# A change to a kernel

A Trainium2 kernel in raw Bass. Each change is traced through the code before it is run; then its result is given, and at the end why.

## The inputs

From the reference program:

~~~python
kernel_name = 'mk_sandwich_d1_jaxref_r2_9c4913'
~~~

The reference program's inputs, by name, type and shape:

~~~text
L0_attn_x: float32 [4, 2048, 512]
L0_attn_Wq: float32 [512, 512]
L0_attn_Wk: float32 [512, 512]
L0_attn_Wv: float32 [512, 512]
L0_attn_Wg: float32 [512, 512]
L0_attn_Wb: float32 [512, 512]
L0_attn_Wa: float32 [16, 512]
L0_attn_dt_bias: float32 [16]
L0_attn_A_log: float32 [16]
L0_attn_norm_w: float32 [32]
L0_attn_Wo: float32 [512, 512]
L0_attn_bo: float32 [512]
L0_ffn_col_emb: float32 [16, 512]
L0_ffn_gate_w1: float32 [512, 256]
L0_ffn_gate_b1: float32 [256]
L0_ffn_gate_w2: float32 [256, 16]
L0_ffn_gate_b2: float32 [16]
L0_ffn_W_cols: float32 [16, 512, 128]
L0_ffn_b_cols: float32 [16, 128]
L0_ffn_proj_w: float32 [2048, 512]
L0_ffn_proj_b: float32 [512]
L0_ffn_ln_g: float32 [512]
L0_ffn_ln_b: float32 [512]
~~~

## The kernel

This version passes the check below. Parts that the changes do not touch are left out, as marked.

~~~python
import math
from contextlib import ExitStack
import concourse.bass as bass
from concourse import mybir
F32 = mybir.dt.float32
I32 = mybir.dt.int32
U32 = mybir.dt.uint32
ALU = mybir.AluOpType
ACT = mybir.ActivationFunctionType
AX = mybir.AxisListType
B, L, D = 4, 2048, 512
H, DH = 16, 32
P = 128
KD = D // P
HP = P // DH
T = 128
NT = L // T
C = DH
NC = T // C
CS = C // 2
G = KD * B
NP = 5
E, N = 16, 128
HID = 256
ROWS = B * L
XSW = D + 4
SHARE = ROWS + 2 * P
PADROW = E // 2 * SHARE
NM = ROWS // P + E - 1
NEG = -1.0e30
WID = [CS - 1 - s for s in range(CS - 1)]
PACKS = [(0, 1, 14), (2, 3, 10), (4, 5, 6), (7, 8, 9, 11, 12, 13)]
ORDER = [s for pack in PACKS for s in pack]
OFF = [G * sum(WID[s] for s in ORDER[:ORDER.index(t)]) for t in range(CS - 1)]
NPAIR = G * sum(WID)
NW = 3
class Chain:
    def __init__(self, eng, sem):
        self.eng, self.sem, self.n = eng, sem, 0
    def __call__(self, ins, behind=0):
        self.n += 1
        ins.then_inc(self.sem, 1)
        self.eng.wait_ge(self.sem, self.n - behind)
    def restart(self):
        self.eng.sem_inc(self.sem, -self.n)
        self.n = 0
def sandwich_kernel(nc, x, w_in, wa, dt_bias, a_log, norm_w, wo, bo, col_emb, gw1, gb1, gw2, gb2,
                    w_cols, b_cols, proj_w, proj_b, ln_g, ln_b,
                    c_sq, c_sel, c_mask, c_iota, c_pad, c_tok, c_row, c_col, out, xs_dram):
    with ExitStack() as ctx:
        def sb(name, shape, dt=F32):
            return ctx.enter_context(nc.sbuf_tensor(name, shape, dt))
        def ps(name, shape):
            return ctx.enter_context(nc.psum_tensor(name, shape, F32))
        def sem(name):
            return ctx.enter_context(nc.semaphore(name))
        squares = sb("squares", [P, 5, P])
        ident, blk1, ucum, ustrict, ones = (squares[:, i, :] for i in range(5))
        sel = sb("sel", [P, C, P])
# ... lines 60 to 73 left out
        ce_s = sb("ce_s", [E, 4])
        eps5 = sb("eps5", [P, 1])
        eps6 = sb("eps6", [P, 1])
        lnq = sb("lnq", [P, 1])
        ln3 = sb("ln3", [P, 1])
        xt = sb("xt", [P, B, D])
        xn = sb("xn", [P, B, D])
        xT = sb("xT", [P, KD, B * T])
        stats = sb("stats", [P, B, 6])
        mv = sb("mv", [P, B, 2])
        ve = sb("ve", [P, B])
        rstd = sb("rstd", [P, B])
        nt1 = sb("nt1", [P, B])
# ... lines 87 to 102 left out
        S = sb("S", [P, G, DH])
# ... lines 104 to 113 left out
        kqd_flat = kqd[:].rearrange("p g c a t -> p (g c a t)")
# ... lines 115 to 118 left out
        A = [A0[:]] + [xt_flat[:, n * G * 2 * C:(n + 1) * G * 2 * C].rearrange("p (g a t) -> p g a t", g=G, a=2)
# ... lines 120 to 135 left out
        junk = qraw0
        tb2 = kq_flat[:, 0:E * P].rearrange("p (e m) -> p e m", e=E)
        tb3 = kq_flat[:, E * P:2 * E * P].rearrange("p (e m) -> p e m", e=E)
        w_flat = w_sb[:].rearrange("p k n -> p (k n)")
        wc = w_flat[:, 0:D].rearrange("p (k n) -> p k n", k=KD)
        pw = w_flat[:, D:2 * D]
        xsT = w_flat[:, 2 * D:3 * D].rearrange("p (k t) -> p k t", k=KD)
        ya, z = w_flat[:, 3 * D:4 * D], w_flat[:, 4 * D:5 * D]
        pb_sb, lg_sb, lb_sb = (w_flat[:, n * D:(n + 1) * D] for n in (5, 6, 7))
        xs = w_flat[:, 8 * D:8 * D + XSW]
        pad = w_flat[:, 10 * D:10 * D + XSW]
        hm = w_flat[:, 12 * D:12 * D + P]
        tb = sb("tb", [P, 10, E])
        krow = sb("krow", [P, P])
        col = sb("col", [P, 5, E])
        tab = sb("tab", [P, 2, P], I32)
        cnt = sb("cnt", [P, E], I32)
        toki = sb("toki", [P, 1], I32)
        bc = sb("bc", [P, 1])
        mst = sb("mst", [P, 6])
        mmv = sb("mmv", [P, 2])
        ms = sb("ms", [P, 4])
        work = [ps(f"work{i}", [P, 512]) for i in range(NW)]
        kkq = ps("kkq", [P, G, 2, C])
        uk = ps("uk", [P, G, C])
        uq = ps("uq", [P, G, C])
        su = ps("su", [P, G, DH])
        loaded = sem("loaded")
        dve_step, act_step, pool_step = sem("dve_step"), sem("act_step"), sem("pool_step")
        names = """x_loaded xt_free xres_loaded dec_free var_ready rstd_raw norm_ready xn_ready
            work_full_a work_full_v z_ready la_e_ready la_l_ready la_ready lax_ready g_copied gT_ready diff_ready
            dec_ready eg_ready q_sq_ready q_r_ready kq_ready_v kq_ready_g kq_ready_p qraw_free beta_ready gate_ready v_ready sil_ready
            kkq_full kkq_free A_ready kt_ready kd_ready pr_copied pr_ready pairs_free
            uk_full uq_free corr_full delT_ready S_ready S_ready_p su_full Sd_ready
            o_full o_sq_ready o_copied o_r_ready ctx_raw ctx_ready y_ready zn_ready x1_ready xf_ready
            h_ready ss_ready lg_ready sig_ready d_ready e_ready oh_ready rank_full slot_ready scat_done store_done x1_free
            ce_sq ce_r ce_n ce_T base_ready setup_v setup_a setup_p table_ready
            m_xs m_wc m_t m_xsT m_h m_hm m_y m_v m_r m_z m_free m_wfree m_add m_pad m_s dec_seen
            silu_free v_free
            """.split()
        s = {n: sem(n) for n in names}
        work_free = [sem(f"work{i}_free") for i in range(NW)]
        block = ctx.enter_context(nc.Block())
        x_v = x.rearrange("b (i t) d -> i t b d", t=T)
        out_v = out.rearrange("b (i t) d -> i t b d", t=T)
        out_rows = out.rearrange("b l d -> (b l) d")
# ... lines 182 to 192 left out
        ALL = 16 * len(loads)
        @block.sync
        def _(sp):
            for dst, src in loads:
                sp.dma_start(dst, src).then_inc(loaded, 16)
            with sp.Fori(0, NT) as i:
                sp.wait_ge(s["xt_free"], 1)
                sp.sem_inc(s["xt_free"], -1)
                sp.dma_start(xt[:], x_v[bass.ds(i, 1)].rearrange("i t b d -> (i t) b d")).then_inc(s["x_loaded"], 16)
                sp.wait_ge(s["x1_free"], 1)
                sp.sem_inc(s["x1_free"], -1)
                sp.dma_start(x1, x_v[bass.ds(i, 1)].rearrange("i t b d -> (i t) b d")).then_inc(s["xres_loaded"], 16)
                sp.wait_ge(s["x1_ready"], 1)
                sp.sem_inc(s["x1_ready"], -1)
                sp.dma_start(out_v[bass.ds(i, 1)].rearrange("i t b d -> (i t) b d"), x1).then_inc(s["store_done"], 16)
                sp.wait_ge(s["store_done"], 16)
                sp.sem_inc(s["store_done"], -16)
                sp.sem_inc(s["dec_free"], 1)
            sp.wait_ge(s["table_ready"], 1)
            sp.sem_inc(s["table_ready"], -1)
            for dst, src in ((pad, c_pad), (pb_sb, proj_b.partition_broadcast(P)), (lg_sb, ln_g.partition_broadcast(P)),
                             (lb_sb, ln_b.partition_broadcast(P))):
                sp.dma_start(dst, src).then_inc(s["m_pad"], 16)
            sp.wait_ge(s["m_pad"], 64)
            sp.sem_inc(s["m_pad"], -64)
            for e in range(E):
                behind = nc.sync.value_load(cnt[0:1, e:e + 1], min_val=0, max_val=PADROW)
                sp.dma_start(xs_dram[bass.ds(behind, P)], pad).then_inc(s["m_pad"], 16)
            sp.dma_start(xs_dram[PADROW:PADROW + P], pad).then_inc(s["m_pad"], 16)
            sp.wait_ge(s["m_pad"], 16 * (E + 1))
            sp.sem_inc(s["m_pad"], -(16 * (E + 1)))
            sp.wait_ge(s["scat_done"], 16 * B * NT)
            with sp.Fori(0, NM) as m:
                e_m = nc.sync.value_load(tab[0:1, 0, bass.ds(m, 1)], min_val=0, max_val=E - 1)
                r_m = nc.sync.value_load(tab[0:1, 1, bass.ds(m, 1)], min_val=0, max_val=PADROW)
                sp.wait_ge(s["m_wfree"], 1)
                sp.sem_inc(s["m_wfree"], -1)
                sp.dma_start(wc, w_cols[bass.ds(e_m, 1)].rearrange("e (k p) n -> p (e k) n", p=P)).then_inc(s["m_wc"], 16)
                sp.dma_start(bc[:], b_cols[bass.ds(e_m, 1)].rearrange("e n o -> (e n) o")).then_inc(s["m_wc"], 16)
                sp.dma_start(pw, proj_w[bass.ds(e_m, 1)].rearrange("e n d -> (e n) d")).then_inc(s["m_wc"], 16)
                sp.wait_ge(s["m_free"], 1)
                sp.sem_inc(s["m_free"], -1)
                sp.dma_start(xs, xs_dram[bass.ds(r_m, P)]).then_inc(s["m_xs"], 16)
        @block.tensor
        def _(pe):
            def into_work(k):
                pe.wait_ge(work_free[k % NW], 1)
                pe.sem_inc(work_free[k % NW], -1)
                return work[k % NW]
            pe.wait_ge(loaded, ALL)
            pe.wait_ge(s["ce_n"], 1)
            pe.sem_inc(s["ce_n"], -1)
            for k in range(KD):
                mm = pe.transpose(work[0][:, k * E:(k + 1) * E], ce[:, k * P:(k + 1) * P], ident[0:E, 0:E])
            mm.then_inc(s["ce_T"], 1)
            with pe.Fori(0, NT):
                k = 0
                pe.wait_ge(s["xn_ready"], B)
                pe.sem_inc(s["xn_ready"], -B)
                for f in range(KD):
# ... lines 253 to 266 left out
                def project(j, hg):
                    w = into_work(k)
                    for f in range(KD):
                        mm = pe.matmul(w[:], w_sb[:, f, j * D + hg * P:j * D + (hg + 1) * P], xT[:, f, :],
                                       start=(f == 0), stop=(f == KD - 1))
                    mm.then_inc(s["work_full_a"], 1)
# ... lines 273 to 286 left out
                for n in range(2 * KD + 1):
# ... lines 288 to 290 left out
                    if n > 0:
                        pe.wait_ge(s["q_sq_ready"], 1)
                        pe.sem_inc(s["q_sq_ready"], -1)
                        w = into_work(k)
                        pe.matmul(w[:], blk1, qsq[(n - 1) % 2], start=True, stop=True).then_inc(s["work_full_a"], 1)
                        k += 1
                def key_products(c):
                    pe.wait_ge(s["kkq_free"], 1)
                    pe.sem_inc(s["kkq_free"], -1)
                    for g in range(G):
                        for h in range(HP):
                            q = slice(DH * h, DH * h + DH)
                            mm = pe.matmul(kkq[q, g], kq[q, g, c, 0, :], kq[q, g, c].rearrange("p a t -> p (a t)"),
                                           start=True, stop=True)
                    mm.then_inc(s["kkq_full"], 1)
# ... lines 306 to 318 left out
                def outputs_of_chunk(c):
                    for g in range(G):
                        for h in range(HP):
                            q = slice(DH * h, DH * h + DH)
                            mm = pe.matmul(uq[q, g, :], delT[c % 2][q, g, :], A[c % 3][q, g, 1, :],
                                           start=False, stop=True, skip_group_check=True)
                    mm.then_inc(s["o_full"], 1)
# ... lines 326 to 382 left out
                for hg in range(KD):
                    pe.wait_ge(s["o_sq_ready"], 1)
                    pe.sem_inc(s["o_sq_ready"], -1)
                    w = into_work(k)
                    pe.matmul(w[:], blk1, qsq[hg % 2], start=True, stop=True).then_inc(s["work_full_a"], 1)
                    k += 1
                pe.wait_ge(s["ctx_ready"], KD)
# ... lines 390 to 436 left out
                                   skip_group_check=True)
                mm.then_inc(s["work_full_v"], 1)
                k += 1
            with pe.Fori(0, NM):
                pe.wait_ge(s["m_xs"], 16)
                pe.sem_inc(s["m_xs"], -16)
                pe.wait_ge(work_free[0], 1)
                pe.sem_inc(work_free[0], -1)
                for f in range(KD):
                    mm = pe.transpose(work[0][:, f * P:(f + 1) * P], xs[:, f * P:(f + 1) * P], ident)
                mm.then_inc(s["m_t"], 1)
                pe.wait_ge(s["m_xsT"], 1)
                pe.sem_inc(s["m_xsT"], -1)
                pe.wait_ge(s["m_wc"], 48)
                pe.sem_inc(s["m_wc"], -48)
                pe.wait_ge(work_free[1], 1)
                pe.sem_inc(work_free[1], -1)
                for f in range(KD):
                    mm = pe.matmul(work[1][:, 0:P], wc[:, f, :], xsT[:, f, :], start=(f == 0), stop=(f == KD - 1))
                mm.then_inc(s["m_h"], 1)
                pe.wait_ge(s["m_hm"], 1)
                pe.sem_inc(s["m_hm"], -1)
                pe.wait_ge(work_free[2], 1)
                pe.sem_inc(work_free[2], -1)
                pe.matmul(work[2][:], hm, pw, start=True, stop=True).then_inc(s["m_y"], 1)
        @block.scalar
        def _(act):
            link = Chain(act, act_step)
            def rsqrt(dst, src, scale=1.0, bias=None, out_bias=None):
                link(nc.scalar.activation(dst, src, ACT.Ln, scale=scale, **({} if bias is None else {"bias": bias})))
                return nc.scalar.activation(dst, dst, ACT.Exp, scale=-0.5,
                                            **({} if out_bias is None else {"bias": out_bias}))
            def load_ln_exp():
                nc.scalar.preload_act_table_set("natural_log_exp_and_others")
            act.wait_ge(loaded, ALL)
            load_ln_exp()
            act.wait_ge(s["setup_v"], 1)
            act.sem_inc(s["setup_v"], -1)
            link(nc.scalar.activation(neg_a[:], neg_a[:], ACT.Exp))
            act.sem_inc(s["setup_a"], 1)
            link(nc.scalar.activation(junk[0:E, :], ce, ACT.Square, accum_out=ce_s[:, 0:1]))
            act.sem_inc(s["ce_sq"], 1)
            act.wait_ge(s["ce_r"], 1)
            act.sem_inc(s["ce_r"], -1)
            rsqrt(ce_s[:, 2:3], ce_s[:, 1:2], scale=1e6, out_bias=ln3[0:E, :]).then_inc(s["ce_sq"], 1)
            link.restart()
            with act.Fori(0, NT):
                k = 0
                load_ln_exp()
                def norm_tokens(dst, src, width):
                    act.wait_ge(s["var_ready"], 1)
                    act.sem_inc(s["var_ready"], -1)
                    rsqrt(rstd[:], ve[:]).then_inc(s["rstd_raw"], 1)
                    act.wait_ge(s["norm_ready"], 1)
                    act.sem_inc(s["norm_ready"], -1)
                    for b in range(B):
                        yield nc.scalar.activation(dst[:, b, 0:D], src[:, b, :], ACT.Identity,
                                                   scale=rstd[:, b:b + 1], bias=nmr[:, b:b + 1])
                for ins in norm_tokens(xn, xt, D):
                    ins.then_inc(s["xn_ready"], 1)
                act.wait_ge(s["la_e_ready"], 1)
                act.sem_inc(s["la_e_ready"], -1)
                link(nc.scalar.activation(alog[:, 2, :], alog[:, 1, :], ACT.Exp, scale=-1.0))
                nc.scalar.activation(alog[:, 3, :], alog[:, 2, :], ACT.Ln, bias=1.0).then_inc(s["la_l_ready"], 1)
                k = KD + 1
                for hg in range(KD):
                    act.wait_ge(s["work_full_a"], 1)
                    act.sem_inc(s["work_full_a"], -1)
                    nc.scalar.activation(vT[:, hg * B:(hg + 1) * B, :].rearrange("p g t -> p (g t)"), work[k % NW][:],
                                         ACT.Copy).then_inc(work_free[k % NW], 1)
                    k += 1
                def decay(hg):
                    act.wait_ge(s["diff_ready"], 1)
                    act.sem_inc(s["diff_ready"], -1)
                    return nc.scalar.activation(dec[:, hg * B:(hg + 1) * B, :], dec[:, hg * B:(hg + 1) * B, :], ACT.Exp)
# ... lines 512 to 526 left out
                for n in range(2 * KD + 1):
# ... lines 528 to 538 left out
                    if n > 0:
# ... lines 540 to 544 left out
                        nc.scalar.activation(r, r, ACT.Exp, scale=-0.5,
                                             **({"bias": lnq[:]} if n <= KD else {})).then_inc(s["q_r_ready"], 1)
                        k += 1
                act.wait_ge(s["qraw_free"], 2)
# ... lines 549 to 555 left out
                for hg in range(KD):
                    act.wait_ge(s["work_full_a"], 1)
                    act.sem_inc(s["work_full_a"], -1)
                    if hg >= 2:
                        act.wait_ge(s["silu_free"], 1)
                        act.sem_inc(s["silu_free"], -1)
                    nc.scalar.activation(sg[hg % 2], work[k % NW][:], ACT.Sigmoid).then_inc(s["gate_ready"], 1)
                    k += 1
                load_ln_exp()
                act.wait_ge(s["silu_free"], 2)
                act.sem_inc(s["silu_free"], -2)
                def copy_pairs(j):
                    nonlocal k
                    act.wait_ge(s["pairs_free"], 1)
                    act.sem_inc(s["pairs_free"], -1)
                    for pack in PACKS:
                        n = G * sum(WID[t0] for t0 in pack)
                        act.wait_ge(s["work_full_a"], 1)
                        act.sem_inc(s["work_full_a"], -1)
                        link(nc.scalar.activation(pairs[j][:, OFF[pack[0]]:OFF[pack[0]] + n], work[k % NW][:, 0:n], ACT.Copy))
                        act.sem_inc(work_free[k % NW], 1)
                        k += 1
                    act.sem_inc(s["pr_copied"], 1)
                def copy_outputs(c):
                    act.wait_ge(s["o_full"], 1)
                    act.sem_inc(s["o_full"], -1)
                    link(nc.scalar.activation(oT[:, :, c * C:(c + 1) * C], uq[:], ACT.Copy))
                    act.sem_inc(s["uq_free"], 1)
# ... lines 584 to 591 left out
                act.sem_inc(s["xt_free"], 1)
                def square_outputs(hg):
                    nc.scalar.activation(qsq[hg % 2], oT[:, hg * B:(hg + 1) * B, :].rearrange("p g t -> p (g t)"),
                                         ACT.Square).then_inc(s["o_sq_ready"], 1)
                for hg in range(2):
                    square_outputs(hg)
                for hg in range(KD):
# ... lines 599 to 605 left out
                    act.sem_inc(work_free[k % NW], 1)
                    nc.scalar.activation(r, r, ACT.Exp, scale=-0.5).then_inc(s["o_r_ready"], 1)
                    if hg + 2 < KD:
                        square_outputs(hg + 2)
# ... lines 610 to 618 left out
                for b in range(B):
                    link(nc.scalar.activation(junk[:], xfw[:, b, 0:D], ACT.Square, accum_out=ssq[:, b:b + 1]))
                act.sem_inc(s["ss_ready"], 1)
                act.wait_ge(s["var_ready"], 1)
                act.sem_inc(s["var_ready"], -1)
                rsqrt(rstd[:], ve[:], scale=1e6, out_bias=ln3[:]).then_inc(s["rstd_raw"], 1)
                for n in range(HID // P):
                    act.wait_ge(s["work_full_a"], 1)
                    act.sem_inc(s["work_full_a"], -1)
# ... lines 628 to 635 left out
                act.sem_inc(s["d_ready"], -1)
                nc.scalar.activation(lt[:, 3], lt[:, 2], ACT.Exp).then_inc(s["e_ready"], 1)
                link.restart()
            with act.Fori(0, NM):
                act.wait_ge(s["m_t"], 1)
                act.sem_inc(s["m_t"], -1)
                link(nc.scalar.activation(xsT.rearrange("p k t -> p (k t)"), work[0][:], ACT.Copy))
                act.sem_inc(work_free[0], 1)
                act.sem_inc(s["m_xsT"], 1)
                act.wait_ge(s["m_h"], 1)
                act.sem_inc(s["m_h"], -1)
                link(nc.scalar.activation(hm, work[1][:, 0:P], ACT.Gelu, bias=bc[:]))
                act.sem_inc(work_free[1], 1)
                act.sem_inc(s["m_hm"], 1)
                for _ in range(2):
                    act.wait_ge(s["m_v"], 1)
                    act.sem_inc(s["m_v"], -1)
                    rsqrt(ms[:, 1:2], ms[:, 0:1]).then_inc(s["m_r"], 1)
                link.restart()
        @block.gpsimd
        def _(pool):
# ... lines 657 to 661 left out
            pool.sem_inc(s["base_ready"], 1)
# ... lines 663 to 668 left out
            with pool.Fori(0, NT) as i:
                pool.wait_ge(s["la_ready"], 1)
                pool.sem_inc(s["la_ready"], -1)
                nc.gpsimd.tensor_copy(lax, la[:].unsqueeze(3).to_broadcast([P, B, H, DH])).then_inc(s["lax_ready"], 1)
                pool.wait_ge(s["dec_free"], 1)
                pool.sem_inc(s["dec_free"], -1)
                for hg in range(KD):
# ... lines 676 to 696 left out
                pool.sem_inc(s["dec_seen"], 1)
                def pairs_times_beta(c, j):
                    pool.wait_ge(s["pr_copied"], 1)
                    pool.sem_inc(s["pr_copied"], -1)
                    for t0 in range(CS - 1):
                        a = pairs[j][:, OFF[t0]:OFF[t0] + G * WID[t0]].rearrange("p (g t) -> p g t", g=G)
                        t = c * C + j * CS + t0 + 1
                        ins = nc.gpsimd.tensor_tensor(a, a, beta[:, :, t:t + WID[t0]], ALU.mult)
                    ins.then_inc(s["pr_ready"], 1)
# ... lines 706 to 718 left out
                for hg in range(KD):
# ... lines 720 to 722 left out
                    nc.gpsimd.tensor_tensor(ctxT[:, gs, :], ctxT[:, gs, :], silu[:, gs, :], ALU.mult)\
                        .then_inc(s["ctx_ready"], 1)
                pool.wait_ge(s["xres_loaded"], 16)
                pool.sem_inc(s["xres_loaded"], -16)
                for b in range(B):
# ... lines 728 to 734 left out
                for b in range(B):
                    nc.gpsimd.indirect_dma_start(
                        xs_dram, bass.IndirectOffsetOnAxis(ap=slot[:, b:b + 1].bitcast(U32), axis=0),
                        xfw[:, b, :], None).then_inc(s["scat_done"], 16)
                pool.wait_ge(s["scat_done"], i * (16 * B) + 16 * B)
                link.restart()
            with pool.Fori(0, NM) as m:
                pool.wait_ge(s["m_z"], 1)
                pool.sem_inc(s["m_z"], -1)
                nc.gpsimd.indirect_dma_start(
                    out_rows, bass.IndirectOffsetOnAxis(ap=toki[:].bitcast(U32), axis=0), z, None,
                    bounds_check=ROWS - 1, oob_is_err=False, compute_op=ALU.add).then_inc(s["m_add"], 16)
                pool.wait_ge(s["m_add"], m * 16 + 16)
                pool.sem_inc(s["m_s"], 1)
        @block.vector
        def _(dve):
            link = Chain(dve, dve_step)
            v = nc.vector
            def refine(r, var, t):
                link(v.tensor_tensor(t, r, r, ALU.mult))
                link(v.tensor_tensor(t, t, var, ALU.mult))
                link(v.tensor_scalar(t, t, -0.5, 1.5, ALU.mult, ALU.add))
                link(v.tensor_tensor(r, r, t, ALU.mult))
            def token_stats(src, b):
                link(v.bn_stats(stats[:, b, :], src[:, b, :]))
                link(v.bn_aggr(mv[:, b, :], stats[:, b, :]))
            def token_norm():
                link(v.tensor_scalar(ve[:], mv[:, :, 1], 1e-5, None, ALU.add))
                dve.sem_inc(s["var_ready"], 1)
                dve.wait_ge(s["rstd_raw"], 1)
                dve.sem_inc(s["rstd_raw"], -1)
                refine(rstd[:], ve[:], nt1[:])
                link(v.scalar_tensor_tensor(nmr[:], mv[:, :, 0], -1.0, rstd[:], ALU.mult, ALU.mult))
                dve.sem_inc(s["norm_ready"], 1)
            dve.wait_ge(loaded, ALL)
            link(v.memset(eps5[:], 1e-5))
            link(v.memset(eps6[:], 1e-6))
            link(v.memset(lnq[:], -0.5 * math.log(DH)))
            link(v.memset(ln3[:], math.log(1e3)))
            dve.sem_inc(s["setup_v"], 1)
            dve.wait_ge(s["setup_a"], 1)
            dve.sem_inc(s["setup_a"], -1)
            link(v.tensor_scalar(neg_a[:], neg_a[:], -1.0, None, ALU.mult))
            dve.wait_ge(s["ce_sq"], 1)
            dve.sem_inc(s["ce_sq"], -1)
            link(v.tensor_scalar(ce_s[:, 1:2], ce_s[:, 0:1], 1e-24, None, ALU.max))
            dve.sem_inc(s["ce_r"], 1)
            dve.wait_ge(s["ce_sq"], 1)
            dve.sem_inc(s["ce_sq"], -1)
            refine(ce_s[:, 2:3], ce_s[:, 1:2], ce_s[:, 3:4])
            link(v.tensor_scalar(ce, ce, ce_s[:, 2:3], None, ALU.mult))
            dve.sem_inc(s["ce_n"], 1)
            dve.wait_ge(s["ce_T"], 1)
            dve.sem_inc(s["ce_T"], -1)
            link(v.tensor_copy(ceT[:].rearrange("p k e -> p (k e)"), work[0][:, 0:KD * E]))
            dve.wait_ge(s["base_ready"], 1)
            dve.sem_inc(s["base_ready"], -1)
            link(v.tensor_copy(tokf[:], tok0[:]))
            link.restart()
            with dve.Fori(0, NT):
                k = 0
                dve.wait_ge(s["x_loaded"], 16)
                dve.sem_inc(s["x_loaded"], -16)
                for b in range(B):
# ... lines 799 to 839 left out
                def decay_products(c):
                    dve.wait_ge(s["kkq_full"], 1)
                    dve.sem_inc(s["kkq_full"], -1)
                    link(v.tensor_tensor(A[c % 3], kkq[:],
                                         dec[:, :, c * C:(c + 1) * C].unsqueeze(2).to_broadcast([P, G, 2, C]), ALU.mult))
                    dve.sem_inc(s["kkq_free"], 1)
                    dve.sem_inc(s["A_ready"], 1)
                dve.wait_ge(s["dec_seen"], 1)
                dve.sem_inc(s["dec_seen"], -1)
                decay_products(0)
# ... lines 850 to 930 left out
                dve.wait_ge(s["ss_ready"], 1)
                dve.sem_inc(s["ss_ready"], -1)
                link(v.tensor_scalar(ve[:], ssq[:], 1e-24, None, ALU.max))
                dve.sem_inc(s["var_ready"], 1)
                dve.wait_ge(s["rstd_raw"], 1)
                dve.sem_inc(s["rstd_raw"], -1)
                refine(rstd[:], ve[:], nt1[:])
                k += HID // P
                dve.wait_ge(s["work_full_v"], 1)
                dve.sem_inc(s["work_full_v"], -1)
# ... lines 941 to 997 left out
            link(v.tensor_tensor(tab[:, 1, :], tabf[:, 3, :], tabf[:, 4, :], ALU.add))
            link(v.tensor_scalar(tab[:, 0, :], tabf[:, 1, :], float(E - 1), None, ALU.min))
            dve.sem_inc(s["table_ready"], 1)
            for n in ("m_free", "m_wfree", "m_s"):
                dve.sem_inc(s[n], 1)
            link.restart()
            with dve.Fori(0, NM):
                def row_norm(dst):
                    link(v.bn_stats(mst[:], ya))
                    link(v.bn_aggr(mmv[:], mst[:]))
                    link(v.tensor_scalar(ms[:, 0:1], mmv[:, 1:2], 1e-5, None, ALU.add))
                    dve.sem_inc(s["m_v"], 1)
                    dve.wait_ge(s["m_r"], 1)
                    dve.sem_inc(s["m_r"], -1)
                    refine(ms[:, 1:2], ms[:, 0:1], ms[:, 2:3])
                    link(v.tensor_scalar(dst, ya, mmv[:, 0:1], ms[:, 1:2], ALU.subtract, ALU.mult))
                dve.wait_ge(s["m_y"], 1)
                dve.sem_inc(s["m_y"], -1)
                dve.sem_inc(s["m_wfree"], 1)
                link(v.scalar_tensor_tensor(ya, work[2][:], xs[:, D:D + 1], xs[:, 0:D], ALU.mult, ALU.add))
                dve.sem_inc(work_free[2], 1)
                dve.wait_ge(s["m_s"], 1)
                dve.sem_inc(s["m_s"], -1)
                link(v.tensor_copy(toki[:], xs[:, D + 1:D + 2]))
                dve.sem_inc(s["m_free"], 1)
                link(v.tensor_tensor(ya, ya, pb_sb, ALU.add))
                row_norm(ya)
                link(v.tensor_tensor(ya, ya, lg_sb, ALU.mult))
                link(v.tensor_tensor(ya, ya, lb_sb, ALU.add))
                row_norm(z)
                dve.sem_inc(s["m_z"], 1)
                link.restart()
def column_rows():
    import numpy as np
    e = np.arange(E)
    front, sign = e // 2 * SHARE, 1 - 2 * (e % 2)
    first = np.where(e % 2, front + SHARE - 1, front)
    behind = np.where(e % 2, first + 1 - P, first)
    return np.stack([first, sign, behind, np.diff(behind, append=PADROW), np.diff(sign, append=0)])
# ... lines 1037 to 1042 left out
    sel = same[:, None, :] & ((p % DH)[:, None] == np.arange(C)[None, :])[:, :, None]
    mask = np.where(np.arange(C)[None, :] >= (p % DH)[:, None], 0.0, NEG)
    iota = np.broadcast_to(np.arange(E), (P, E))
    pad = np.zeros((P, XSW))
# ... lines 1047 to 1052 left out
def kernel(**inputs):
# ... lines 1054 to 1068 left out
    for name, v in laid.items():
        arrays[f"in_{name}"] = v = np.ascontiguousarray(v)
        args[name] = nc.dram_tensor(f"in_{name}", v.shape, mybir.dt.from_np(v.dtype), kind="ExternalInput").ap()
    out = nc.dram_tensor("out", (B, L, D), F32, kind="ExternalOutput").ap()
    xs_dram = nc.dram_tensor("xs_rows", (PADROW + P, XSW), F32, kind="Internal").ap()
# ... lines 1074 to 1076 left out
~~~

## The check

Each version is built for the chip and then run in the instruction-level simulator with its race detector on. The run must end, and the outputs must be finite and agree with the reference within bounds. A version can fail by a data race, a semaphore race, a deadlock, NaN or inf, wrong values, a read of memory that it has not written, or a refusal by the build. The simulator fills memory that was never written with NaN and refuses most reads of bytes that still belong to an earlier tile.

## Change 1, to the kernel above

~~~diff
--- before.py
+++ after.py
@@ -26,7 +26,9 @@
 XSW = D + 4
 SHARE = ROWS + 2 * P
 PADROW = E // 2 * SHARE
-NM = ROWS // P + E - 1
+MQ = 4
+NM = -(-(ROWS // P + E - 1) // MQ) * MQ
+RSQRT_GUESS = float(0x5f3759df)
 NEG = -1.0e30
 WID = [CS - 1 - s for s in range(CS - 1)]
 PACKS = [(0, 1, 14), (2, 3, 10), (4, 5, 6), (7, 8, 9, 11, 12, 13)]
@@ -75,7 +77,6 @@
         eps5 = sb("eps5", [P, 1])
         eps6 = sb("eps6", [P, 1])
         lnq = sb("lnq", [P, 1])
-        ln3 = sb("ln3", [P, 1])
         xt = sb("xt", [P, B, D])
         xn = sb("xn", [P, B, D])
         xT = sb("xT", [P, KD, B * T])
@@ -136,44 +137,54 @@
         junk = qraw0
         tb2 = kq_flat[:, 0:E * P].rearrange("p (e m) -> p e m", e=E)
         tb3 = kq_flat[:, E * P:2 * E * P].rearrange("p (e m) -> p e m", e=E)
+        sel_flat = sel[:].rearrange("p s l -> p (s l)")
         w_flat = w_sb[:].rearrange("p k n -> p (k n)")
-        wc = w_flat[:, 0:D].rearrange("p (k n) -> p k n", k=KD)
-        pw = w_flat[:, D:2 * D]
-        xsT = w_flat[:, 2 * D:3 * D].rearrange("p (k t) -> p k t", k=KD)
-        ya, z = w_flat[:, 3 * D:4 * D], w_flat[:, 4 * D:5 * D]
-        pb_sb, lg_sb, lb_sb = (w_flat[:, n * D:(n + 1) * D] for n in (5, 6, 7))
-        xs = w_flat[:, 8 * D:8 * D + XSW]
-        pad = w_flat[:, 10 * D:10 * D + XSW]
-        hm = w_flat[:, 12 * D:12 * D + P]
+        def side_by_side(flat, at, n, width):
+            return [flat[:, at + i * width:at + (i + 1) * width] for i in range(n)]
+        wc = [a.rearrange("p (k n) -> p k n", k=KD) for a in side_by_side(w_flat, 0, MQ, D)]
+        pw = side_by_side(w_flat, MQ * D, MQ, D)
+        pb_sb, lg_sb, lb_sb = side_by_side(w_flat, 2 * MQ * D, 3, D)
+        xs = side_by_side(w_flat, (2 * MQ + 3) * D, MQ, XSW)
+        pad = w_flat[:, (2 * MQ + 3) * D + MQ * XSW:(2 * MQ + 3) * D + (MQ + 1) * XSW]
+        xsb, ya = side_by_side(kqd_flat, 0, MQ, D), side_by_side(kqd_flat, MQ * D, MQ, D)
+        z = side_by_side(sel_flat, 0, MQ, D)
+        xsT = [a.rearrange("p (k t) -> p k t", k=KD) for a in side_by_side(sel_flat, MQ * D, 2, D)]
+        hm = side_by_side(sel_flat, (MQ + 2) * D, 2, P)
         tb = sb("tb", [P, 10, E])
         krow = sb("krow", [P, P])
         col = sb("col", [P, 5, E])
         tab = sb("tab", [P, 2, P], I32)
         cnt = sb("cnt", [P, E], I32)
-        toki = sb("toki", [P, 1], I32)
-        bc = sb("bc", [P, 1])
-        mst = sb("mst", [P, 6])
-        mmv = sb("mmv", [P, 2])
-        ms = sb("ms", [P, 4])
+        toki = sb("toki", [P, MQ], I32)
+        bc = sb("bc", [P, MQ])
+        mst = sb("mst", [P, 2, 6])
+        mmv = sb("mmv", [P, 2, 2])
+        ms = sb("ms", [P, 2, MQ, 2])
+        mt = sb("mt", [P, 3, 2])
         work = [ps(f"work{i}", [P, 512]) for i in range(NW)]
         kkq = ps("kkq", [P, G, 2, C])
         uk = ps("uk", [P, G, C])
         uq = ps("uq", [P, G, C])
         su = ps("su", [P, G, DH])
+        kkq_flat = kkq[:].rearrange("p g a t -> p (g a t)")
+        m_tp = [w[:] for w in work[0:2]]
+        m_hp = [a[:].rearrange("p g t -> p (g t)")[:, 0:P] for a in (uk, uq)]
+        m_yp = [kkq_flat[:, n * D:(n + 1) * D] for n in range(2)]
         loaded = sem("loaded")
         dve_step, act_step, pool_step = sem("dve_step"), sem("act_step"), sem("pool_step")
-        names = """x_loaded xt_free xres_loaded dec_free var_ready rstd_raw norm_ready xn_ready
+        names = """x_loaded xt_free xres_loaded dec_free norm_ready xn_ready
             work_full_a work_full_v z_ready la_e_ready la_l_ready la_ready lax_ready g_copied gT_ready diff_ready
             dec_ready eg_ready q_sq_ready q_r_ready kq_ready_v kq_ready_g kq_ready_p qraw_free beta_ready gate_ready v_ready sil_ready
             kkq_full kkq_free A_ready kt_ready kd_ready pr_copied pr_ready pairs_free
             uk_full uq_free corr_full delT_ready S_ready S_ready_p su_full Sd_ready
             o_full o_sq_ready o_copied o_r_ready ctx_raw ctx_ready y_ready zn_ready x1_ready xf_ready
             h_ready ss_ready lg_ready sig_ready d_ready e_ready oh_ready rank_full slot_ready scat_done store_done x1_free
-            ce_sq ce_r ce_n ce_T base_ready setup_v setup_a setup_p table_ready
-            m_xs m_wc m_t m_xsT m_h m_hm m_y m_v m_r m_z m_free m_wfree m_add m_pad m_s dec_seen
+            ce_sq ce_n ce_T base_ready setup_v setup_a setup_p table_ready
+            m_xs_p m_xsb m_t m_t_free m_xsT m_h m_h_free m_hm m_y m_y_free m_n m_free m_wfree m_add m_pad dec_seen
             silu_free v_free
             """.split()
         s = {n: sem(n) for n in names}
+        m_xs, m_wc = ([sem(f"{n}{u}") for u in range(MQ)] for n in ("m_xs", "m_wc"))
         work_free = [sem(f"work{i}_free") for i in range(NW)]
         block = ctx.enter_context(nc.Block())
         x_v = x.rearrange("b (i t) d -> i t b d", t=T)
@@ -222,17 +233,20 @@
             sp.wait_ge(s["m_pad"], 16 * (E + 1))
             sp.sem_inc(s["m_pad"], -(16 * (E + 1)))
             sp.wait_ge(s["scat_done"], 16 * B * NT)
-            with sp.Fori(0, NM) as m:
-                e_m = nc.sync.value_load(tab[0:1, 0, bass.ds(m, 1)], min_val=0, max_val=E - 1)
-                r_m = nc.sync.value_load(tab[0:1, 1, bass.ds(m, 1)], min_val=0, max_val=PADROW)
-                sp.wait_ge(s["m_wfree"], 1)
-                sp.sem_inc(s["m_wfree"], -1)
-                sp.dma_start(wc, w_cols[bass.ds(e_m, 1)].rearrange("e (k p) n -> p (e k) n", p=P)).then_inc(s["m_wc"], 16)
-                sp.dma_start(bc[:], b_cols[bass.ds(e_m, 1)].rearrange("e n o -> (e n) o")).then_inc(s["m_wc"], 16)
-                sp.dma_start(pw, proj_w[bass.ds(e_m, 1)].rearrange("e n d -> (e n) d")).then_inc(s["m_wc"], 16)
-                sp.wait_ge(s["m_free"], 1)
-                sp.sem_inc(s["m_free"], -1)
-                sp.dma_start(xs, xs_dram[bass.ds(r_m, P)]).then_inc(s["m_xs"], 16)
+            with sp.Fori(0, NM // MQ) as q:
+                for u in range(MQ):
+                    e_m = nc.sync.value_load(tab[0:1, 0, bass.ds(q * MQ + u, 1)], min_val=0, max_val=E - 1)
+                    r_m = nc.sync.value_load(tab[0:1, 1, bass.ds(q * MQ + u, 1)], min_val=0, max_val=PADROW)
+                    sp.wait_ge(s["m_free"], 1)
+                    sp.sem_inc(s["m_free"], -1)
+                    sp.dma_start(xs[u], xs_dram[bass.ds(r_m, P)]).then_inc(m_xs[u], 16)
+                    sp.wait_ge(s["m_wfree"], 1)
+                    sp.sem_inc(s["m_wfree"], -1)
+                    sp.dma_start(wc[u], w_cols[bass.ds(e_m, 1)].rearrange("e (k p) n -> p (e k) n", p=P))\
+                        .then_inc(m_wc[u], 16)
+                    sp.dma_start(bc[:, u:u + 1], b_cols[bass.ds(e_m, 1)].rearrange("e n o -> (e n) o"))\
+                        .then_inc(m_wc[u], 16)
+                    sp.dma_start(pw[u], proj_w[bass.ds(e_m, 1)].rearrange("e n d -> (e n) d")).then_inc(m_wc[u], 16)
         @block.tensor
         def _(pe):
             def into_work(k):
@@ -437,35 +451,38 @@
                                    skip_group_check=True)
                 mm.then_inc(s["work_full_v"], 1)
                 k += 1
-            with pe.Fori(0, NM):
-                pe.wait_ge(s["m_xs"], 16)
-                pe.sem_inc(s["m_xs"], -16)
-                pe.wait_ge(work_free[0], 1)
-                pe.sem_inc(work_free[0], -1)
-                for f in range(KD):
-                    mm = pe.transpose(work[0][:, f * P:(f + 1) * P], xs[:, f * P:(f + 1) * P], ident)
-                mm.then_inc(s["m_t"], 1)
-                pe.wait_ge(s["m_xsT"], 1)
-                pe.sem_inc(s["m_xsT"], -1)
-                pe.wait_ge(s["m_wc"], 48)
-                pe.sem_inc(s["m_wc"], -48)
-                pe.wait_ge(work_free[1], 1)
-                pe.sem_inc(work_free[1], -1)
-                for f in range(KD):
-                    mm = pe.matmul(work[1][:, 0:P], wc[:, f, :], xsT[:, f, :], start=(f == 0), stop=(f == KD - 1))
-                mm.then_inc(s["m_h"], 1)
-                pe.wait_ge(s["m_hm"], 1)
-                pe.sem_inc(s["m_hm"], -1)
-                pe.wait_ge(work_free[2], 1)
-                pe.sem_inc(work_free[2], -1)
-                pe.matmul(work[2][:], hm, pw, start=True, stop=True).then_inc(s["m_y"], 1)
+            with pe.Fori(0, NM // MQ):
+                for pair in range(MQ // 2):
+                    tiles = (2 * pair, 2 * pair + 1)
+                    for u in tiles:
+                        pe.wait_ge(m_xs[u], 16)
+                        pe.sem_inc(m_xs[u], -16)
+                        pe.sem_inc(s["m_xs_p"], 1)
+                        pe.wait_ge(s["m_t_free"], 1)
+                        pe.sem_inc(s["m_t_free"], -1)
+                        for f in range(KD):
+                            mm = pe.transpose(m_tp[u % 2][:, f * P:(f + 1) * P], xs[u][:, f * P:(f + 1) * P], ident)
+                        mm.then_inc(s["m_t"], 1)
+                    for u in tiles:
+                        pe.wait_ge(m_wc[u], 48)
+                        pe.sem_inc(m_wc[u], -48)
+                        pe.wait_ge(s["m_xsT"], 1)
+                        pe.sem_inc(s["m_xsT"], -1)
+                        pe.wait_ge(s["m_h_free"], 1)
+                        pe.sem_inc(s["m_h_free"], -1)
+                        for f in range(KD):
+                            mm = pe.matmul(m_hp[u % 2], wc[u][:, f, :], xsT[u % 2][:, f, :],
+                                           start=(f == 0), stop=(f == KD - 1))
+                        mm.then_inc(s["m_h"], 1)
+                    for u in tiles:
+                        pe.wait_ge(s["m_hm"], 1)
+                        pe.sem_inc(s["m_hm"], -1)
+                        pe.wait_ge(s["m_y_free"], 1)
+                        pe.sem_inc(s["m_y_free"], -1)
+                        pe.matmul(m_yp[u % 2], hm[u % 2], pw[u], start=True, stop=True).then_inc(s["m_y"], 1)
         @block.scalar
         def _(act):
             link = Chain(act, act_step)
-            def rsqrt(dst, src, scale=1.0, bias=None, out_bias=None):
-                link(nc.scalar.activation(dst, src, ACT.Ln, scale=scale, **({} if bias is None else {"bias": bias})))
-                return nc.scalar.activation(dst, dst, ACT.Exp, scale=-0.5,
-                                            **({} if out_bias is None else {"bias": out_bias}))
             def load_ln_exp():
                 nc.scalar.preload_act_table_set("natural_log_exp_and_others")
             act.wait_ge(loaded, ALL)
@@ -476,17 +493,11 @@
             act.sem_inc(s["setup_a"], 1)
             link(nc.scalar.activation(junk[0:E, :], ce, ACT.Square, accum_out=ce_s[:, 0:1]))
             act.sem_inc(s["ce_sq"], 1)
-            act.wait_ge(s["ce_r"], 1)
-            act.sem_inc(s["ce_r"], -1)
-            rsqrt(ce_s[:, 2:3], ce_s[:, 1:2], scale=1e6, out_bias=ln3[0:E, :]).then_inc(s["ce_sq"], 1)
             link.restart()
             with act.Fori(0, NT):
                 k = 0
                 load_ln_exp()
                 def norm_tokens(dst, src, width):
-                    act.wait_ge(s["var_ready"], 1)
-                    act.sem_inc(s["var_ready"], -1)
-                    rsqrt(rstd[:], ve[:]).then_inc(s["rstd_raw"], 1)
                     act.wait_ge(s["norm_ready"], 1)
                     act.sem_inc(s["norm_ready"], -1)
                     for b in range(B):
@@ -619,9 +630,6 @@
                 for b in range(B):
                     link(nc.scalar.activation(junk[:], xfw[:, b, 0:D], ACT.Square, accum_out=ssq[:, b:b + 1]))
                 act.sem_inc(s["ss_ready"], 1)
-                act.wait_ge(s["var_ready"], 1)
-                act.sem_inc(s["var_ready"], -1)
-                rsqrt(rstd[:], ve[:], scale=1e6, out_bias=ln3[:]).then_inc(s["rstd_raw"], 1)
                 for n in range(HID // P):
                     act.wait_ge(s["work_full_a"], 1)
                     act.sem_inc(s["work_full_a"], -1)
@@ -636,21 +644,21 @@
                 act.sem_inc(s["d_ready"], -1)
                 nc.scalar.activation(lt[:, 3], lt[:, 2], ACT.Exp).then_inc(s["e_ready"], 1)
                 link.restart()
-            with act.Fori(0, NM):
-                act.wait_ge(s["m_t"], 1)
-                act.sem_inc(s["m_t"], -1)
-                link(nc.scalar.activation(xsT.rearrange("p k t -> p (k t)"), work[0][:], ACT.Copy))
-                act.sem_inc(work_free[0], 1)
-                act.sem_inc(s["m_xsT"], 1)
-                act.wait_ge(s["m_h"], 1)
-                act.sem_inc(s["m_h"], -1)
-                link(nc.scalar.activation(hm, work[1][:, 0:P], ACT.Gelu, bias=bc[:]))
-                act.sem_inc(work_free[1], 1)
-                act.sem_inc(s["m_hm"], 1)
-                for _ in range(2):
-                    act.wait_ge(s["m_v"], 1)
-                    act.sem_inc(s["m_v"], -1)
-                    rsqrt(ms[:, 1:2], ms[:, 0:1]).then_inc(s["m_r"], 1)
+            with act.Fori(0, NM // MQ):
+                for pair in range(MQ // 2):
+                    tiles = (2 * pair, 2 * pair + 1)
+                    for u in tiles:
+                        act.wait_ge(s["m_t"], 1)
+                        act.sem_inc(s["m_t"], -1)
+                        link(nc.scalar.activation(xsT[u % 2].rearrange("p k t -> p (k t)"), m_tp[u % 2], ACT.Copy))
+                        act.sem_inc(s["m_t_free"], 1)
+                        act.sem_inc(s["m_xsT"], 1)
+                    for u in tiles:
+                        act.wait_ge(s["m_h"], 1)
+                        act.sem_inc(s["m_h"], -1)
+                        link(nc.scalar.activation(hm[u % 2], m_hp[u % 2], ACT.Gelu, bias=bc[:, u:u + 1]))
+                        act.sem_inc(s["m_h_free"], 1)
+                        act.sem_inc(s["m_hm"], 1)
                 link.restart()
         @block.gpsimd
         def _(pool):
@@ -738,39 +746,56 @@
                         xfw[:, b, :], None).then_inc(s["scat_done"], 16)
                 pool.wait_ge(s["scat_done"], i * (16 * B) + 16 * B)
                 link.restart()
-            with pool.Fori(0, NM) as m:
-                pool.wait_ge(s["m_z"], 1)
-                pool.sem_inc(s["m_z"], -1)
-                nc.gpsimd.indirect_dma_start(
-                    out_rows, bass.IndirectOffsetOnAxis(ap=toki[:].bitcast(U32), axis=0), z, None,
-                    bounds_check=ROWS - 1, oob_is_err=False, compute_op=ALU.add).then_inc(s["m_add"], 16)
-                pool.wait_ge(s["m_add"], m * 16 + 16)
-                pool.sem_inc(s["m_s"], 1)
+            def add_bias(u):
+                pool.wait_ge(s["m_xs_p"], 1)
+                pool.sem_inc(s["m_xs_p"], -1)
+                nc.gpsimd.tensor_tensor(xsb[u], xs[u][:, 0:D], pb_sb, ALU.add).then_inc(s["m_xsb"], 1)
+            def four_tiles(q, last):
+                for pair in range(MQ // 2):
+                    tiles = (2 * pair, 2 * pair + 1)
+                    if pair:
+                        pool.wait_ge(s["m_add"], q * (16 * MQ) + 32)
+                    if not (last and pair):
+                        for u in tiles:
+                            add_bias((u + 2) % MQ)
+                    for u in tiles:
+                        pool.wait_ge(s["m_n"], 1)
+                        pool.sem_inc(s["m_n"], -1)
+                        link(nc.gpsimd.tensor_scalar(z[u], ya[u], ms[:, 0, u, 0:1], ms[:, 1, u, 0:1], ALU.mult, ALU.add))
+                        link(nc.gpsimd.tensor_copy(toki[:, u:u + 1], xs[u][:, D + 1:D + 2]))
+                        pool.sem_inc(s["m_free"], 1)
+                        nc.gpsimd.indirect_dma_start(
+                            out_rows, bass.IndirectOffsetOnAxis(ap=toki[:, u:u + 1].bitcast(U32), axis=0), z[u], None,
+                            bounds_check=ROWS - 1, oob_is_err=False, compute_op=ALU.add).then_inc(s["m_add"], 16)
+                link.restart()
+            for u in range(2):
+                add_bias(u)
+            with pool.Fori(0, NM // MQ - 1) as q:
+                four_tiles(q, False)
+            four_tiles(NM // MQ - 1, True)
+            pool.wait_ge(s["m_add"], 16 * NM)
         @block.vector
         def _(dve):
             link = Chain(dve, dve_step)
             v = nc.vector
-            def refine(r, var, t):
-                link(v.tensor_tensor(t, r, r, ALU.mult))
-                link(v.tensor_tensor(t, t, var, ALU.mult))
-                link(v.tensor_scalar(t, t, -0.5, 1.5, ALU.mult, ALU.add))
-                link(v.tensor_tensor(r, r, t, ALU.mult))
+            def rsqrt(r, var, t):
+                link(v.tensor_scalar(r.bitcast(I32), var.bitcast(I32), -0.5, RSQRT_GUESS, ALU.mult, ALU.add))
+                for _ in range(3):
+                    link(v.tensor_tensor(t, r, r, ALU.mult))
+                    link(v.scalar_tensor_tensor(t, t, -0.5, var, ALU.mult, ALU.mult))
+                    link(v.scalar_tensor_tensor(r, t, 1.5, r, ALU.add, ALU.mult))
             def token_stats(src, b):
                 link(v.bn_stats(stats[:, b, :], src[:, b, :]))
                 link(v.bn_aggr(mv[:, b, :], stats[:, b, :]))
             def token_norm():
                 link(v.tensor_scalar(ve[:], mv[:, :, 1], 1e-5, None, ALU.add))
-                dve.sem_inc(s["var_ready"], 1)
-                dve.wait_ge(s["rstd_raw"], 1)
-                dve.sem_inc(s["rstd_raw"], -1)
-                refine(rstd[:], ve[:], nt1[:])
+                rsqrt(rstd[:], ve[:], nt1[:])
                 link(v.scalar_tensor_tensor(nmr[:], mv[:, :, 0], -1.0, rstd[:], ALU.mult, ALU.mult))
                 dve.sem_inc(s["norm_ready"], 1)
             dve.wait_ge(loaded, ALL)
             link(v.memset(eps5[:], 1e-5))
             link(v.memset(eps6[:], 1e-6))
             link(v.memset(lnq[:], -0.5 * math.log(DH)))
-            link(v.memset(ln3[:], math.log(1e3)))
             dve.sem_inc(s["setup_v"], 1)
             dve.wait_ge(s["setup_a"], 1)
             dve.sem_inc(s["setup_a"], -1)
@@ -778,10 +803,7 @@
             dve.wait_ge(s["ce_sq"], 1)
             dve.sem_inc(s["ce_sq"], -1)
             link(v.tensor_scalar(ce_s[:, 1:2], ce_s[:, 0:1], 1e-24, None, ALU.max))
-            dve.sem_inc(s["ce_r"], 1)
-            dve.wait_ge(s["ce_sq"], 1)
-            dve.sem_inc(s["ce_sq"], -1)
-            refine(ce_s[:, 2:3], ce_s[:, 1:2], ce_s[:, 3:4])
+            rsqrt(ce_s[:, 2:3], ce_s[:, 1:2], ce_s[:, 3:4])
             link(v.tensor_scalar(ce, ce, ce_s[:, 2:3], None, ALU.mult))
             dve.sem_inc(s["ce_n"], 1)
             dve.wait_ge(s["ce_T"], 1)
@@ -931,10 +953,7 @@
                 dve.wait_ge(s["ss_ready"], 1)
                 dve.sem_inc(s["ss_ready"], -1)
                 link(v.tensor_scalar(ve[:], ssq[:], 1e-24, None, ALU.max))
-                dve.sem_inc(s["var_ready"], 1)
-                dve.wait_ge(s["rstd_raw"], 1)
-                dve.sem_inc(s["rstd_raw"], -1)
-                refine(rstd[:], ve[:], nt1[:])
+                rsqrt(rstd[:], ve[:], nt1[:])
                 k += HID // P
                 dve.wait_ge(s["work_full_v"], 1)
                 dve.sem_inc(s["work_full_v"], -1)
@@ -998,34 +1017,36 @@
             link(v.tensor_tensor(tab[:, 1, :], tabf[:, 3, :], tabf[:, 4, :], ALU.add))
             link(v.tensor_scalar(tab[:, 0, :], tabf[:, 1, :], float(E - 1), None, ALU.min))
             dve.sem_inc(s["table_ready"], 1)
-            for n in ("m_free", "m_wfree", "m_s"):
-                dve.sem_inc(s[n], 1)
+            for n, free in (("m_free", MQ), ("m_wfree", MQ), ("m_t_free", 2), ("m_h_free", 2), ("m_y_free", 2)):
+                dve.sem_inc(s[n], free)
             link.restart()
-            with dve.Fori(0, NM):
-                def row_norm(dst):
-                    link(v.bn_stats(mst[:], ya))
-                    link(v.bn_aggr(mmv[:], mst[:]))
-                    link(v.tensor_scalar(ms[:, 0:1], mmv[:, 1:2], 1e-5, None, ALU.add))
-                    dve.sem_inc(s["m_v"], 1)
-                    dve.wait_ge(s["m_r"], 1)
-                    dve.sem_inc(s["m_r"], -1)
-                    refine(ms[:, 1:2], ms[:, 0:1], ms[:, 2:3])
-                    link(v.tensor_scalar(dst, ya, mmv[:, 0:1], ms[:, 1:2], ALU.subtract, ALU.mult))
-                dve.wait_ge(s["m_y"], 1)
-                dve.sem_inc(s["m_y"], -1)
-                dve.sem_inc(s["m_wfree"], 1)
-                link(v.scalar_tensor_tensor(ya, work[2][:], xs[:, D:D + 1], xs[:, 0:D], ALU.mult, ALU.add))
-                dve.sem_inc(work_free[2], 1)
-                dve.wait_ge(s["m_s"], 1)
-                dve.sem_inc(s["m_s"], -1)
-                link(v.tensor_copy(toki[:], xs[:, D + 1:D + 2]))
-                dve.sem_inc(s["m_free"], 1)
-                link(v.tensor_tensor(ya, ya, pb_sb, ALU.add))
-                row_norm(ya)
-                link(v.tensor_tensor(ya, ya, lg_sb, ALU.mult))
-                link(v.tensor_tensor(ya, ya, lb_sb, ALU.add))
-                row_norm(z)
-                dve.sem_inc(s["m_z"], 1)
+            with dve.Fori(0, NM // MQ):
+                def row_stats(u):
+                    link(v.bn_stats(mst[:, u % 2], ya[u]))
+                    link(v.bn_aggr(mmv[:, u % 2], mst[:, u % 2]))
+                def row_rsqrt(r):
+                    link(v.tensor_scalar(mt[:, 0], mmv[:, :, 1], 1e-5, None, ALU.add))
+                    rsqrt(r, mt[:, 0], mt[:, 1])
+                for pair in range(MQ // 2):
+                    tiles = (2 * pair, 2 * pair + 1)
+                    for u in tiles:
+                        dve.wait_ge(s["m_xsb"], 1)
+                        dve.sem_inc(s["m_xsb"], -1)
+                        dve.wait_ge(s["m_y"], 1)
+                        dve.sem_inc(s["m_y"], -1)
+                        dve.sem_inc(s["m_wfree"], 1)
+                        link(v.scalar_tensor_tensor(ya[u], m_yp[u % 2], xs[u][:, D:D + 1], xsb[u], ALU.mult, ALU.add))
+                        dve.sem_inc(s["m_y_free"], 1)
+                        row_stats(u)
+                    row_rsqrt(mt[:, 2])
+                    for u in tiles:
+                        link(v.scalar_tensor_tensor(ya[u], ya[u], mmv[:, u % 2, 0:1], lg_sb, ALU.subtract, ALU.mult))
+                        link(v.scalar_tensor_tensor(ya[u], ya[u], mt[:, 2, u % 2:u % 2 + 1], lb_sb, ALU.mult, ALU.add))
+                        row_stats(u)
+                    r = ms[:, 0, 2 * pair:2 * pair + 2, 0]
+                    row_rsqrt(r)
+                    link(v.scalar_tensor_tensor(ms[:, 1, 2 * pair:2 * pair + 2, 0], mmv[:, :, 0], -1.0, r, ALU.mult, ALU.mult))
+                    dve.sem_inc(s["m_n"], 2)
                 link.restart()
 def column_rows():
     import numpy as np
~~~

### Trace

1. The diff in order:
- Constants: `MQ = 4`; `NM` becomes ceil(79/4)*4 = 80; `RSQRT_GUESS`.
- Buffers: `ln3` dropped. `w_flat` is recut into wc, pw, constants, xs and pad. `kqd_flat` holds xsb and ya; `sel_flat` holds z, xsT and hm. Small tiles grow and `mt` is new.
- PSUM views: m_tp on work0/1, m_hp on uk/uq, m_yp on the two halves of kkq.
- Semaphores: var_ready, rstd_raw, ce_r, m_v, m_r, m_z and m_s go. Per-slot m_xs and m_wc, and m_xs_p, m_xsb, m_n, m_t_free, m_h_free and m_y_free, arrive.
- pe, act and dve final loops run 20 trips of four tiles, in pairs; sp's runs 20 trips of four tiles, and pool's runs 19, in pairs, with the last four tiles after the loop.
- Reciprocal square root moves from ScalarE to VectorE as a bit guess plus three Newton steps, in setup, main loop and tail.

2. Extents. kqd is 16*4*2*32 = 4096 words; xsb takes 0..2047, ya 2048..4095, an exact fit. sel is 32*128 = 4096; z takes 0..2047, xsT 2048..3071, hm 3072..3327. In w_flat: wc to 2048, pw to 4096, constants to 5632, xs to 5632+4*516 = 7696, pad to 8212. The declaration of `w_sb` is left out. With exactly 4*2048 = 8192 words pad would overrun by 20; a wider row would hold it. The printed lines do not decide this, so it stays a residual risk.

3. PSUM. uk and uq are 512 fp32 each, one bank; kkq is 1024, two banks; with three work tiles and su that makes 8. m_hp uses the first 128 columns of a bank, and m_yp[n] is exactly bank n of kkq. Each matmul stays in one bank with its own start flag. The two m_tp views are whole work tiles. The new accesses never put two accumulation groups into one bank at once.

4. Does pe overwrite a bank still being read when the tail starts? It no longer waits on work_free, but on `m_t_free`, given 2 by dve after `table_ready`. By then dve has consumed the last rank results, which follow all main-loop act and dve reads. h and y banks use the same kind of grant, so their earlier readers are behind it too.

5. Bank rotation. Tile n waits for the n-th m_t_free credit, hence for act's copy of tile n-2, after a `link` wait. m_h_free follows a linked Gelu; m_y_free follows a linked dve read. Tiles 0, 1, 2 use banks 0, 1, 0. The last tile, 79, uses bank 1 after the copy of 77. The counts keep the order.

6. xsT and hm. Act rewrites xsT[0] for tile 2 after m_t of tile 2, and it has already waited m_h of tile 0. It rewrites hm[0] for tile 2 after m_h of tile 2, whose matmul follows the y matmul of tile 0 on pe. The Trainium skill says matmuls start and complete in program order, so that read is finished.

7. Loads. Each slot has its own m_xs[u] and m_wc[u]: 16 and 48 per use. Slot 0 is reissued for tile 4 only after m_free and m_wfree credits for tile 0, both past pe's decrements. A wait for 48 thus cannot be met by a later tile's increments. m_wfree follows m_y, past wc, pw and Gelu's bc. m_free is pool's, after the linked toki copy and after m_n, which follows dve's xs scalar read, the transposes and the xsb add.

8. Pool-to-dve reuse. Prologue adds 0, 1; trip q adds 2, 3 in pair 0 and next 0, 1 in pair 1; final trip adds only 2, 3. Total: 2 + 19*4 + 2 = 80, matching dve's 80 waits. xsb[0] is rewritten for tile 4 after m_n of tiles 0 and 1, so dve has read it. Could dve overwrite ya[0] or ms while pool reads? It first waits m_xsb of tile 4, issued after pool's linked z of tiles 0 and 1. Slots 2 and 3 follow the same pattern one pair later.

9. Can `add_bias` ahead of m_n deadlock? Trip 0 pair 0 needs xs 2, 3: m_free starts at 4, and pe completes pair 0 with no help from pool. Pair 1 needs xs 4, 5: pool has given m_free twice. sp additionally needs m_wfree for tile 0 before loading tile 5's rows, and dve gave that at m_y 0. pe must finish tiles 2, 3, needing m_y_free from dve's pair 0, already possible. sp waits for tile 6 only after tile 5's loads. In trip 19, no next add is requested. No cycle appears.

10. m_add. Before the pair-1 wait of trip q, 4q+2 adds have been issued, and the threshold is 64q+32, the full total. At q=0 that is 32, at q=10 it is 672, at q=19 it is 1248; final 1280 = 16*80. The partial-count hazard that the Trainium skill describes for DMAs sharing a semaphore needs a threshold below the issued total; each wait demands all of it. z[0] for tile 4 is behind 32; z[2] for tile 6 is behind 96. toki columns likewise.

11. Now up to four accumulating DMAs overlap on `out_rows`. The skill warns that overlapping accumulates on the same bytes lose one. Are rows repeated? Each token is scattered once, through one `slot[:, b:b+1]`; shares have 2*P slack, and tiles partition each column's rows. Tokens in flight are distinct. Pad entries rely on `bounds_check=ROWS - 1`, `oob_is_err=False`; the value of pad's token column is left out but unchanged. Earlier stores to out precede the loads through `store_done` on sp.

12. Tile 79. tab has 128 columns, so index 79 is written. `np.diff(behind, append=PADROW)` and sign appended to 0 send tiles past the last column to PADROW, and e is clamped to 15. PADROW..PADROW+127 was pad-filled. It adds nothing to real rows.

13. The new rsqrt. Int32 bits convert to fp32, times -0.5 plus 0x5f3759df, below 2^31, written back as int32. Losing low bits only perturbs the guess. Newton: t = r*r, t = -0.5*t*var, r = (t+1.5)*r; three rounds reach fp32 level. At the clamp 1e-24, r is near 1e12 and r*r near 1e24, finite. Each op is linked, closing same-engine stale reads. Strided [P,2] views have equal element size under bitcast.

14. Lost waits in the main loop. Act used to write rstd; now dve does. Act's xn reads finish before pe projects, and dve reaches the second norm only after that pipeline. Its second-norm reads come before `zn_ready`, behind which pool gives `y_ready`, and dve awaits that before the third norm; the third-norm reads feed the rows squared before `ss_ready`, which dve awaits. Setup: ce_sq is incremented once and waited once. Calls to the deleted helpers inside left-out lines cannot be seen.

15. Row math. First stats, then `(ya-mean)*lg_sb` times rstd plus lb_sb, restats, ms[0]=rstd, ms[1]=-mean*rstd; pool forms ya*ms0+ms1. row_stats(0) overwrites only mmv[:,0], and tile 1 still reads mmv[:,1]. pb is included in xsb. This equals the old formula.

16. Weighing: no certain failure appears in the printed lines. The riskiest new access is the overlapping accumulate into `out_rows` with z reuse, closed by `pool.wait_ge(s["m_add"], q * (16 * MQ) + 32)` and distinct tokens. Residual risks are the unseen w_sb width and detector treatment of concurrent indirect adds. The forecast is a pass.

Verdict before the run: it passes the check (chance of passing: 80 in 100).

### Result

The version passed the check.

## Why change 1 passed

A near version failed with a semaphore race:

~~~text
SemaphoreRace: SP (I-424) increments semaphore 178:m_xs from 0 to 16 and is not ordered after PE (I-2700)'s wait for it >= 16, which can be met by SP (I-374) (incremented it to 16) and also by this update: on hardware the wait may pass after either.
~~~

From that version to this one:

~~~diff
--- before.py
+++ after.py
@@ -181,8 +181,9 @@
             h_ready ss_ready lg_ready sig_ready d_ready e_ready oh_ready rank_full slot_ready scat_done store_done x1_free
             ce_sq ce_n ce_T base_ready setup_v setup_a setup_p table_ready
-            m_xs m_xs_p m_xsb m_wc m_t m_t_free m_xsT m_h m_h_free m_hm m_y m_y_free m_n m_free m_wfree m_add m_pad dec_seen
+            m_xs_p m_xsb m_t m_t_free m_xsT m_h m_h_free m_hm m_y m_y_free m_n m_free m_wfree m_add m_pad dec_seen
             silu_free v_free
             """.split()
         s = {n: sem(n) for n in names}
+        m_xs, m_wc = ([sem(f"{n}{u}") for u in range(MQ)] for n in ("m_xs", "m_wc"))
         work_free = [sem(f"work{i}_free") for i in range(NW)]
         block = ctx.enter_context(nc.Block())
@@ -239,12 +240,12 @@
                     sp.wait_ge(s["m_free"], 1)
                     sp.sem_inc(s["m_free"], -1)
-                    sp.dma_start(xs[u], xs_dram[bass.ds(r_m, P)]).then_inc(s["m_xs"], 16)
+                    sp.dma_start(xs[u], xs_dram[bass.ds(r_m, P)]).then_inc(m_xs[u], 16)
                     sp.wait_ge(s["m_wfree"], 1)
                     sp.sem_inc(s["m_wfree"], -1)
                     sp.dma_start(wc[u], w_cols[bass.ds(e_m, 1)].rearrange("e (k p) n -> p (e k) n", p=P))\
-                        .then_inc(s["m_wc"], 16)
+                        .then_inc(m_wc[u], 16)
                     sp.dma_start(bc[:, u:u + 1], b_cols[bass.ds(e_m, 1)].rearrange("e n o -> (e n) o"))\
-                        .then_inc(s["m_wc"], 16)
-                    sp.dma_start(pw[u], proj_w[bass.ds(e_m, 1)].rearrange("e n d -> (e n) d")).then_inc(s["m_wc"], 16)
+                        .then_inc(m_wc[u], 16)
+                    sp.dma_start(pw[u], proj_w[bass.ds(e_m, 1)].rearrange("e n d -> (e n) d")).then_inc(m_wc[u], 16)
         @block.tensor
         def _(pe):
@@ -455,6 +456,6 @@
                     tiles = (2 * pair, 2 * pair + 1)
                     for u in tiles:
-                        pe.wait_ge(s["m_xs"], 16)
-                        pe.sem_inc(s["m_xs"], -16)
+                        pe.wait_ge(m_xs[u], 16)
+                        pe.sem_inc(m_xs[u], -16)
                         pe.sem_inc(s["m_xs_p"], 1)
                         pe.wait_ge(s["m_t_free"], 1)
@@ -464,6 +465,6 @@
                         mm.then_inc(s["m_t"], 1)
                     for u in tiles:
-                        pe.wait_ge(s["m_wc"], 48)
-                        pe.sem_inc(s["m_wc"], -48)
+                        pe.wait_ge(m_wc[u], 48)
+                        pe.sem_inc(m_wc[u], -48)
                         pe.wait_ge(s["m_xsT"], 1)
                         pe.sem_inc(s["m_xsT"], -1)
~~~

The place most easily broken is the load handshake. sp may have up to four row loads in flight, since `m_free` and `m_wfree` each start at `MQ`. In the near version all of them incremented one `m_xs`, and pe waited for 16 on it. The message names that case: an SP increment of `m_xs` from 0 to 16 is not ordered after PE's wait for >= 16, and another SP update can meet the same wait.

The differing lines give every slot its own semaphore: `.then_inc(m_xs[u], 16)` with `pe.wait_ge(m_xs[u], 16)`, and likewise `m_wc[u]` with 48. Slot u is loaded again only after `sp.wait_ge(s["m_free"], 1)` takes a credit that pool gives after `m_n`. That follows pe's wait and decrement for the same slot through the transposes, the matmuls and dve. The weights follow `m_wfree`, given after `m_y`.

The rule is in the message and in the Trainium skill: DMAs in flight that share a semaphore can fill each other's count, so a slot that is waited for while another slot's load may be in flight, with its increment ordered neither after that wait nor after the increments which that wait counts, needs its own, unless the wait asks for the full count of all that are in flight. The near version's `m_wc` had the same shape; the message does not name it. On a chip, pe could likely transpose rows that had not fully landed (not run). In the kernel before the change, one `m_free` credit kept one row load in flight.

The trace in hindsight. Step 7 decided it: per-slot semaphores, reissue only behind the credits. Step 9 holds as well: sp takes the fifth `m_wfree` credit, which dve gives at tile 0's `m_y`, for tile 4's weights, and these come before tile 5's rows in sp's order. Step 14's "dve reaches the second norm only after that pipeline" holds. Step 3's count of 8 banks holds, as does step 8's 80. Step 2 rested on the unprinted w_sb declaration, step 11 on the pad's token column, step 14 on left-out lines. The pass settles the build's acceptance of the extents and the detector's view of the overlapping adds, but nothing about the chip.

To carry over. When a load loop goes from one buffer to several in flight, check that each in-flight slot has its own DMA semaphore, or that each wait asks for the full count of all in flight, and that the increment of the next load on that semaphore is ordered after the consumer's wait on it or after the increments which that wait counted.
